# Attention block: the next item's first score matmuls and exponentials issued ahead of the current item's gate matmuls, with the gate projection moved to other PSUM banks

A Trainium2 kernel in raw Bass, reviewed for correctness before it was run.

## The reference

~~~python
import numpy as np
import jax
import jax.numpy as jnp
def _softmax(x, axis=-1):
    return jax.nn.softmax(x, axis=axis)
def _gelu(x):
    return jax.nn.gelu(x, approximate=True)
def _silu(x):
    return jax.nn.silu(x)
def _sigmoid(x):
    return jax.nn.sigmoid(x)
def _layernorm(x, axis=-1, eps=1e-5):
    m = jnp.mean(x, axis=axis, keepdims=True)
    v = jnp.var(x, axis=axis, keepdims=True)
    return (x - m) / jnp.sqrt(v + eps)
def _scatter_add(tgt, idx, src, axis=0):
    return tgt.at[idx].add(src)
def _segment_sum(src, seg, n):
    return jax.ops.segment_sum(src, seg, n)
kernel_name = 'mk_early_fusion_d1_tok_img512_eceded'
def setup_inputs(seed: int = 0):
    np.random.seed(seed)
    _w = jnp.asarray
    def _rec_inputs():
        import jax
        import jax.numpy as jnp
        _rk = jax.random.key(seed)
        x = (-0.000356955 + 1 * jax.random.normal(jax.random.fold_in(_rk, 1), (32, 3, 224, 224), jnp.float32))
        txt = (0.0185972 + 1.43333 * jax.random.normal(jax.random.fold_in(_rk, 2), (32, 77, 512), jnp.float32))
        return x, txt
    x, txt = _rec_inputs()
    def _L0_tok_setup():
        import jax, jax.numpy as jnp
        import numpy as np
        key = jax.random.key(seed)
        k1, k2, k3 = jax.random.split(key, 3)
        B, C, H, W = (128, 3, 224, 224)
        E, p = (512, 16)
        K = C * p * p
        img = jax.random.normal(k1, (B, C, H, W), dtype=jnp.float32)
        w = jax.random.normal(k2, (E, K), dtype=jnp.float32) * (1.0 / np.sqrt(K))
        b = jax.random.normal(k3, (E,), dtype=jnp.float32)
        return {'img': img, 'w': w, 'b': b, 'patch_size': p}
    _L0_tok_all = _L0_tok_setup()
    _L0_tok_in = {k: v for k, v in _L0_tok_all.items() if k in ('w', 'b', )}
    del _L0_tok_all
    def _L0_attn_setup():
        import jax, jax.numpy as jnp
        import numpy as np
        B, T, DIM = (4, 2048, 512)
        H = 8
        HD = DIM // H
        ALPHA = 100.0
        EPS = 1e-10
        key = jax.random.key(seed)
        k1, k2, k3, k4 = jax.random.split(key, 4)
        x = jax.random.normal(k1, (B, T, DIM), dtype=jnp.float32)
        W_qkv = jax.random.normal(k2, (DIM, 2 * DIM), dtype=jnp.float32) * DIM ** (-0.5)
        W_proj = jax.random.normal(k3, (DIM, DIM), dtype=jnp.float32) * DIM ** (-0.5)
        b_proj = jax.random.normal(k4, (DIM,), dtype=jnp.float32) * 0.01
        return {'x': x, 'W_qkv': W_qkv, 'W_proj': W_proj, 'b_proj': b_proj}
    _L0_attn_all = _L0_attn_setup()
    _L0_attn_in = {k: v for k, v in _L0_attn_all.items() if k in ('W_qkv', 'W_proj', 'b_proj', )}
    del _L0_attn_all
    def _L0_ffn_setup():
        import jax, jax.numpy as jnp
        import numpy as np
        B, S, D, F, E = (8, 4096, 512, 2048, 8)
        INIT_LAMBDA = 0.2
        LN_EPS = 1e-05
        LN_MERGE = 0.03
        key = jax.random.key(seed)
        ks = jax.random.split(key, 12)
        n = lambda k, shp, s=1.0: jax.random.normal(k, shp, dtype=jnp.float32) * s
        return {'hidden_states': n(ks[0], (B, S, D)), 'gfc1_w': n(ks[1], (D, D), 0.01), 'gfc1_b': jnp.zeros((D,), jnp.float32), 'gfc2_w': n(ks[2], (E, D), 0.01), 'gfc2_b': jnp.full((E,), INIT_LAMBDA, dtype=jnp.float32), 'W1': n(ks[3], (F, D), 0.02), 'b1': jnp.zeros((F,), jnp.float32), 'W2': n(ks[4], (D, F), 0.02), 'b2': jnp.zeros((D,), jnp.float32), 'ln_g': jnp.ones((D,), jnp.float32), 'ln_b': jnp.zeros((D,), jnp.float32), 'tv_W1': n(ks[5], (E, F, D), 0.02), 'tv_b1': n(ks[6], (E, F), 0.02), 'tv_W2': n(ks[7], (E, D, F), 0.02), 'tv_b2': n(ks[8], (E, D), 0.02), 'tv_ln_g': n(ks[9], (E, D), 0.02), 'tv_ln_b': n(ks[10], (E, D), 0.02)}
    _L0_ffn_all = _L0_ffn_setup()
    _L0_ffn_in = {k: v for k, v in _L0_ffn_all.items() if k in ('gfc1_w', 'gfc1_b', 'gfc2_w', 'gfc2_b', 'W1', 'b1', 'W2', 'b2', 'ln_g', 'ln_b', 'tv_W1', 'tv_b1', 'tv_W2', 'tv_b2', 'tv_ln_g', 'tv_ln_b', )}
    del _L0_ffn_all
    return {
        "x": x,
        "txt": txt,
        "L0_tok_w": _L0_tok_in["w"],
        "L0_tok_b": _L0_tok_in["b"],
        "L0_attn_W_qkv": _L0_attn_in["W_qkv"],
        "L0_attn_W_proj": _L0_attn_in["W_proj"],
        "L0_attn_b_proj": _L0_attn_in["b_proj"],
        "L0_ffn_gfc1_w": _L0_ffn_in["gfc1_w"],
        "L0_ffn_gfc1_b": _L0_ffn_in["gfc1_b"],
        "L0_ffn_gfc2_w": _L0_ffn_in["gfc2_w"],
        "L0_ffn_gfc2_b": _L0_ffn_in["gfc2_b"],
        "L0_ffn_W1": _L0_ffn_in["W1"],
        "L0_ffn_b1": _L0_ffn_in["b1"],
        "L0_ffn_W2": _L0_ffn_in["W2"],
        "L0_ffn_b2": _L0_ffn_in["b2"],
        "L0_ffn_ln_g": _L0_ffn_in["ln_g"],
        "L0_ffn_ln_b": _L0_ffn_in["ln_b"],
        "L0_ffn_tv_W1": _L0_ffn_in["tv_W1"],
        "L0_ffn_tv_b1": _L0_ffn_in["tv_b1"],
        "L0_ffn_tv_W2": _L0_ffn_in["tv_W2"],
        "L0_ffn_tv_b2": _L0_ffn_in["tv_b2"],
        "L0_ffn_tv_ln_g": _L0_ffn_in["tv_ln_g"],
        "L0_ffn_tv_ln_b": _L0_ffn_in["tv_ln_b"],
    }
def reference(x, txt, L0_tok_w, L0_tok_b, L0_attn_W_qkv, L0_attn_W_proj, L0_attn_b_proj, L0_ffn_gfc1_w, L0_ffn_gfc1_b, L0_ffn_gfc2_w, L0_ffn_gfc2_b, L0_ffn_W1, L0_ffn_b1, L0_ffn_W2, L0_ffn_b2, L0_ffn_ln_g, L0_ffn_ln_b, L0_ffn_tv_W1, L0_ffn_tv_b1, L0_ffn_tv_W2, L0_ffn_tv_b2, L0_ffn_tv_ln_g, L0_ffn_tv_ln_b):
    import jax
    import jax.numpy as jnp
    def _L0_tok_ref(img, w, b, patch_size):
        import jax, jax.numpy as jnp
        import numpy as np
        B, C, H, W = img.shape
        p = patch_size
        Hp, Wp = (H // p, W // p)
        S = Hp * Wp
        patches = img.reshape(B, C, Hp, p, Wp, p)
        patches = patches.transpose(0, 2, 4, 1, 3, 5).reshape(B, S, C * p * p)
        out = jnp.einsum('bsk,ek->bse', patches, w) + b
        return out
    def _L0_attn_ref(x, W_qkv, W_proj, b_proj):
        import jax, jax.numpy as jnp
        import numpy as np
        B, T, DIM = (4, 2048, 512)
        H = 8
        HD = DIM // H
        ALPHA = 100.0
        EPS = 1e-10
        b, t, dim = x.shape
        qkv = x @ W_qkv
        qkv = qkv.reshape(b, t, HD, 2, H)
        qk = jnp.transpose(qkv[:, :, :, 0, :], (0, 3, 1, 2))
        v = jnp.transpose(qkv[:, :, :, 1, :], (0, 3, 1, 2))
        q = qk
        qsq = jnp.sum(q * q, axis=-1)
        dots = jnp.einsum('bhtd,bhsd->bhts', q, q)
        score = -(qsq[..., :, None] + qsq[..., None, :] - 2.0 * dots)
        a = jnp.sqrt(jnp.sum(q * q, axis=(2, 3), keepdims=True))
        x_norm = jnp.sqrt(jnp.sum(x * x, axis=-1))
        bmax = jnp.max(x_norm, axis=1).reshape(b, 1, 1, 1)
        scale = 1.0 / (a * bmax + EPS)
        attn = jax.nn.softmax(ALPHA * score * scale, axis=-1)
        out = jnp.einsum('bhts,bhsd->bhtd', attn, v)
        out = jnp.transpose(out, (0, 2, 1, 3)).reshape(b, t, dim)
        return out @ W_proj + b_proj
    def _L0_ffn_ref(hidden_states, gfc1_w, gfc1_b, gfc2_w, gfc2_b, W1, b1, W2, b2, ln_g, ln_b, tv_W1, tv_b1, tv_W2, tv_b2, tv_ln_g, tv_ln_b):
        import jax, jax.numpy as jnp
        import numpy as np
        B, S, D, F, E = (8, 4096, 512, 2048, 8)
        INIT_LAMBDA = 0.2
        LN_EPS = 1e-05
        LN_MERGE = 0.03
        x = hidden_states
        gh = jax.nn.relu(jnp.einsum('bsd,hd->bsh', x, gfc1_w) + gfc1_b)
        g = (jnp.einsum('bsh,eh->bse', gh, gfc2_w) + gfc2_b).mean(axis=1)
        W1m = W1 + jnp.einsum('be,efd->bfd', g, tv_W1)
        b1m = b1 + g @ tv_b1
        W2m = W2 + jnp.einsum('be,edf->bdf', g, tv_W2)
        b2m = b2 + g @ tv_b2
        lng = ln_g + LN_MERGE * (tv_ln_g - ln_g).sum(axis=0)
        lnb = ln_b + LN_MERGE * (tv_ln_b - ln_b).sum(axis=0)
        h = jax.nn.relu(jnp.einsum('bsd,bfd->bsf', x, W1m) + b1m[:, None, :])
        out = jnp.einsum('bsf,bdf->bsd', h, W2m) + b2m[:, None, :]
        res = x + out
        mu = res.mean(axis=-1, keepdims=True)
        var = res.var(axis=-1, keepdims=True)
        return (res - mu) * jax.lax.rsqrt(var + LN_EPS) * lng + lnb
    h = _L0_tok_ref(x, L0_tok_w, L0_tok_b, 16)
    h = jnp.concatenate([h, txt], axis=1)
    h = h + _L0_attn_ref(_layernorm(h, axis=-1), L0_attn_W_qkv, L0_attn_W_proj, L0_attn_b_proj)
    h = h + _L0_ffn_ref(_layernorm(h, axis=-1), L0_ffn_gfc1_w, L0_ffn_gfc1_b, L0_ffn_gfc2_w, L0_ffn_gfc2_b, L0_ffn_W1, L0_ffn_b1, L0_ffn_W2, L0_ffn_b2, L0_ffn_ln_g, L0_ffn_ln_b, L0_ffn_tv_W1, L0_ffn_tv_b1, L0_ffn_tv_W2, L0_ffn_tv_b2, L0_ffn_tv_ln_g, L0_ffn_tv_ln_b)
    return h
_drawn_inputs = setup_inputs
def setup_inputs(seed=0):
    import zlib
    import numpy as np
    out = dict(_drawn_inputs(seed))
    spreads = {'L0_ffn_gfc1_b': (0.0, 0.8),
     'L0_ffn_gfc2_b': (0.20000000298023224, 0.6),
     'L0_ffn_b1': (0.0, 0.363),
     'L0_ffn_b2': (0.0, 0.271),
     'L0_ffn_ln_g': (1.0, 0.2),
     'L0_ffn_ln_b': (0.0, 0.1)}
    factors = {'L0_attn_b_proj': 8.0,
     'L0_ffn_gfc1_w': 5.319,
     'L0_ffn_gfc2_w': 4.337,
     'L0_ffn_tv_b1': 8.0,
     'L0_ffn_tv_b2': 8.0,
     'L0_ffn_tv_ln_g': 60.037,
     'L0_ffn_tv_ln_b': 64.0}
    for name, (base, spread) in spreads.items():
        noise = np.random.default_rng([zlib.crc32(name.encode()), seed]).standard_normal(out[name].shape)
        drawn = base * np.exp(spread * noise) if base else spread * noise
        out[name] = jnp.asarray(drawn.astype(out[name].dtype))
    for name, factor in factors.items():
        out[name] = (out[name] * factor).astype(out[name].dtype)
    return out
~~~

## The kernel before

This version passed the check below.

Parts that the change does not touch are left out, as marked.

~~~python
from contextlib import ExitStack
import concourse.bass as bass
from concourse import mybir
F32 = mybir.dt.float32
F32R = mybir.dt.float32r
ALU = mybir.AluOpType
ACT = mybir.ActivationFunctionType
AX = mybir.AxisListType
P = 128
PATCH = 16
ALPHA = 100.0
ATTN_EPS = 1e-10
LN_EPS = 1e-5
LN_MERGE = 0.03
GROUP = 8
STRIPE = P // GROUP
class Chain:
    def __init__(self, eng, sem, turn=0, per_turn=0):
        self.eng, self.sem, self.turn, self.per_turn, self.n = eng, sem, turn, per_turn, 0
    def done(self, ins):
        ins.then_inc(self.sem, 1)
        self.n += 1
# ... lines 23 to 28 left out
def early_fusion(nc, x, txt, tok_w, tok_b, w_qkv, w_proj, b_proj, gfc1_w, gfc1_b, gfc2_w, gfc2_b,
                 W1, b1, W2, b2, ln_g, ln_b, tv_W1, tv_b1, tv_W2, tv_b2, tv_ln_g, tv_ln_b, out):
    B, C, IMG, _ = x.shape
    HP = IMG // PATCH
    NPATCH = HP * HP
    S = NPATCH + txt.shape[1]
    SE = S + S % 2
    D = tok_w.shape[0]
    DC = D // P
    HEADS, HD = 8, 64
    E, F, _ = tv_W1.shape
    CI = C * PATCH
    HALF = HP // 2
    TILES = [(0, HALF * HP), (HALF * HP, HALF * HP), (NPATCH, S - NPATCH)]
    NT = len(TILES)
    CHUNKS = F // P
    GROUPS = B // GROUP
    TURNS = B // 2
    def scratch(name, shape, dtype=F32):
        return nc.dram_tensor(name, shape, dtype, kind="Internal").ap()
    h2_dram = scratch("h2_scratch", (B, S, D))
    x2_dram = scratch("x2_scratch", (B, P, 2, DC, SE))
    gh_dram = scratch("gh_scratch", (B, P, DC))
    w1_dram = scratch("w1_scratch", (2, F, D))
# ... lines 53 to 56 left out
    with ExitStack() as whole:
        in_use = []
        def sem(name):
            in_use.append(nc.alloc_semaphore(name))
# ... lines 61 to 67 left out
        ps = whole.enter_context(nc.psum_tensor("ps", [P, 8, 512], F32))
        ident = whole.enter_context(nc.sbuf_tensor("ident", [P, P], F32))
        norm_gain = whole.enter_context(nc.sbuf_tensor("norm_gain", [P, D], F32))
# ... lines 71 to 73 left out
def prepare_and_attend(env):
# ... lines 75 to 78 left out
    S, SE, D, DC, HEADS, HD, E, F, CI, HP, HALF, TILES, NT, TURNS, C, IMG = [env[k] for k in (
        "S SE D DC HEADS HD E F CI HP HALF TILES NT TURNS C IMG").split()]
    PAIRS_J = PATCH // 2
    PIECE = D * F // P // TURNS
    with ExitStack() as scope:
        def sb(name, shape, dt=F32):
            return scope.enter_context(nc.sbuf_tensor(name, shape, dt))
# ... lines 86 to 88 left out
        norm_bias = sb("norm_bias", [P, D])
        gate_bias = sb("gate_bias", [P, DC])
        ones = sb("ones", [P, P])
        wq = sb("wq", [P, 2, DC, D], F32R)
        wv = sb("wv", [P, 2, DC, D], F32R)
        wp = sb("wp", [P, 2, DC, D], F32R)
        wg = sb("wg", [P, 2, DC, D], F32R)
        with ExitStack() as inner:
            def sbi(name, shape, dt=F32):
                return inner.enter_context(nc.sbuf_tensor(name, shape, dt))
# ... lines 99 to 108 left out
            with nc.Block() as block:
                @block.sync
                def _(sp):
# ... lines 112 to 115 left out
                    for dst, src in ((tok_bias, tok_b), (proj_bias, b_proj), (norm_gain, ln_g), (norm_bias, ln_b)):
                        sp.dma_start(dst[:], src.partition_broadcast(P)).then_inc(ld_rows, 16)
                    with nc.allow_non_contiguous_dma(reason="512 bias values, once"):
                        sp.dma_start(gate_bias[:], gfc1_b.rearrange("(c p) -> p c", p=P)).then_inc(ld_rows, 16)
                    sp.dma_start(tv_norm[:], tv_ln_g.rearrange("e d -> (e d)").partition_broadcast(P)
                                 .rearrange("p (e d) -> p e d", e=E)).then_inc(ld_tvg, 16)
# ... lines 122 to 152 left out
                def _(dve):
# ... lines 154 to 162 left out
                    for dc in range(DC):
                        dve.wait_ge(prep_pe, PAIRS_J + dc + 1)
                        split([wg[:, k, dc, :] for k in range(2)], ps[:, dc, :])
                    dve.wait_ge(ld_qkv, 16)
                    for dc in range(DC):
# ... lines 168 to 187 left out
        rows = [sb(f"rows{p}", [P, NT, D]) for p in range(2)]
        xT = [sb(f"xT{p}", [P, 2, DC, SE], F32R) for p in range(2)]
        v = [sb(f"v{p}", [P, NT, HEADS, P]) for p in range(2)]
        q_keys = sb("q_keys", [P, HEADS, SE])
        q_queries = sb("q_queries", [P, HEADS, SE])
        squared = sb("squared", [P, HEADS // 2, SE])
        pick_squares = sb("pick_squares", [P, 2])
        raw_base = sb("raw_base", [P, PIECE])
        base_high = sb("base_high", [P, PIECE], F32R)
        base_low = sb("base_low", [P, PIECE], F32R)
        PROBS = 4
        probs = sb("probs", [P, PROBS, NT, SE])
        denoms = sb("denoms", [P, 2, SE])
        inv_denoms = sb("inv_denoms", [P, 2, SE])
        attn = sb("attn", [P, 2, SE])
        stats = [sb(f"stats{p}", [P, NT, 6]) for p in range(2)]
        moments = [sb(f"moments{p}", [P, NT, 2]) for p in range(2)]
# ... lines 205 to 213 left out
        inv = [sb(f"inv{p}", [P, HEADS]) for p in range(2)]
        exp_scale = [sb(f"exp_scale{p}", [P, HEADS]) for p in range(2)]
        neg_scale = [sb(f"neg_scale{p}", [P, HEADS]) for p in range(2)]
        exp_bias = [sb(f"exp_bias{p}", [P, NT, HEADS]) for p in range(2)]
        gate_sum = [sb(f"gate_sum{p}", [P, DC]) for p in range(2)]
        patch_ld = pair("patch_ld")
        txt_ld, h_free, xT_free, h2_out, x2_out = pair("txt_ld"), pair("h_free"), pair("xT_free"), pair("h2_out"), pair("x2_out")
        init = sem("init")
        tok_mm, x1T_mm, v_mm, qsq_mm, a_mm = pair("tok_mm"), pair("x1T_mm"), pair("v_mm"), pair("qsq_mm"), pair("a_mm")
        qT_mm, score_mm, pv_mm, proj_mm = pair("qT_mm"), pair("score_mm"), pair("pv_mm"), pair("proj_mm")
        x2T_mm, gate_mm = pair("x2T_mm"), pair("gate_mm")
        var1, var2, std1, std2 = pair("var1"), pair("var2"), pair("std1"), pair("std2")
        x1_ready, x2_ready, top_ready, top_done = pair("x1_ready"), pair("x2_ready"), pair("top_ready"), pair("top_done")
        x1T_high, x1T_low, aT_high, aT_low = pair("x1T_high"), pair("x1T_low"), pair("aT_high"), pair("aT_low")
        x2T_high, x2T_low = pair("x2T_high"), pair("x2T_low")
        v_copied, qsq_ready, roots = pair("v_copied"), pair("qsq_ready"), pair("roots")
        scales, keys_ready, queries_ready, exp_done = pair("scales"), pair("keys_ready"), pair("queries_ready"), pair("exp_done")
        denoms_ready, divided, biased, h2_biased, gate_done = (
            pair("denoms_ready"), pair("divided"), pair("biased"), pair("h2_biased"), pair("gate_done"))
        first_dve, unit_dve = sem("first_dve"), pair("unit_dve")
        squares_ready = pair("squares_ready")
        stats_done, idle = sem("stats_done"), sem("idle")
        base_ld, base_rounded, base_split, base_out = sem("base_ld"), sem("base_rounded"), sem("base_split"), sem("base_out")
        base_src = [w.rearrange("(p r) c -> p (r c)", p=P) for w in (W1, W2)]
        base_dst = [w.rearrange("k (p r) c -> k p (r c)", p=P) for w in (w1_dram, w2_dram)]
        x_view = x.rearrange("b c (hp i) w -> b c i hp w", i=PATCH)
        TOK_BANKS = [7, 6]
        X1T_BANKS = [5, 6, 7]
        QT_BANKS = [5, 6, 0, 1]
        V_BANKS = [6, 4, 5]
        QSQ_BANK, A_BANK = 1, 0
        PV_BANKS = [2, 3, 4]
        PROJ_BANKS = X2T_BANKS = [7, 2, 3]
        HP2 = HEADS // 2
        def half(hd):
            return slice(0, HD) if hd % 2 == 0 else slice(HD, P)
        def other(hd):
            return half(hd + 1)
        with nc.Block() as block:
            def units(eng, unit):
                with eng.Fori(0, TURNS - 1) as i:
                    unit(i, 0, i, True, True)
                    unit(i, 1, i + 1, True, True)
                unit(TURNS - 1, 0, TURNS - 1, True, False)
                unit(TURNS - 1, 1, TURNS, False, False)
            @block.sync
            def _(sp):
                def load_patches(b, t):
                    for shift in range(2):
                        for c in range(C):
                            at = shift * CI + c * PATCH
                            sp.dma_start(patches[t][at:at + PATCH, :, 0:IMG - shift],
                                         x_view[b, c][:, HALF * t:HALF * (t + 1), shift:IMG]).then_inc(patch_ld[t], 16)
                def load_txt(b, p):
                    sp.dma_start(h[p][0:TILES[2][1], 2, :], txt[b]).then_inc(txt_ld[p], 16)
                def unit(i, p, j, has_next, has_second):
                    sp.dma_start(raw_base[:], base_src[p][:, bass.ts(i, PIECE)]).then_inc(base_ld, 16)
                    if has_second:
# ... lines 272 to 286 left out
                    sp.wait_ge(x2T_low[p], NT * i + NT)
                    sp.wait_ge(gate_done[p], DC * i + 2 * DC)
                    stand(sp, idle)
                    sp.dma_start(x2_dram[2 * i + p], xT[p][:].bitcast(F32)).then_inc(x2_out[p], 16)
# ... lines 291 to 306 left out
            def _(pool):
                def begin(i, p):
# ... lines 309 to 313 left out
                    for t, (at, n) in enumerate(TILES):
                        nc.gpsimd.tensor_tensor(h[p][0:n, t, :], h[p][0:n, t, :], proj_bias[0:n, :],
                                                ALU.add).then_inc(biased[p], 1)
                def unit(i, p, j, has_next, has_second):
                    pool.wait_ge(base_ld, 32 * i + 16 * p + 16)
                    stand(pool, idle)
# ... lines 320 to 335 left out
            def _(pe):
                PARTS = ((0, 0), (1, 0), (0, 1))
                def rows_out(dst, w, p, cols):
# ... lines 339 to 342 left out
                    return m
                def columns_out(dst, w, p, chunk):
                    for n, (wk, xk) in enumerate(PARTS):
                        for dc in range(DC):
# ... lines 347 to 356 left out
                def tokens(i, p, before=None, between=None):
                    for t in range(2):
                        if t and between is not None:
                            sums_of_squares(*between)
                        if before is not None:
                            if t == 0:
                                pe.wait_ge(x2T_low[p], NT * before[0] + 1)
                            else:
                                pe.wait_ge(v_copied[1 - p], NT * before[1] + 1)
                        pe.wait_ge(patch_ld[t], 2 * C * 16 * (2 * i + p + 1))
                        if t and before is None and p:
                            pe.wait_ge(v_copied[0], 1)
                        for jj in range(PAIRS_J):
                            m = pe.matmul(ps[0:TILES[t][1], TOK_BANKS[t], :], patches[t][:, :, 2 * jj:IMG:PATCH],
                                          tok_wT[:, jj, :], start=(jj == 0), stop=(jj == PAIRS_J - 1))
                        m.then_inc(tok_mm[p], 1)
                def queries(i, p):
                    pe.wait_ge(x1T_low[p], NT * i + NT)
                    for k in range(HP2):
                        columns_out(ps[:, QT_BANKS[k], 0:SE], wq, p, k).then_inc(qT_mm[p], 1)
                def values(i, p):
                    pe.wait_ge(squares_ready[p], HP2 * i + 2)
                    for t, (at, n) in enumerate(TILES):
                        rows_out(ps[0:n, V_BANKS[t], :], wv, p, slice(at, at + n)).then_inc(v_mm[p], 1)
                def squares(i, p):
                    pe.wait_ge(squares_ready[p], HP2 * i + HP2)
                    for t, (at, n) in enumerate(TILES):
                        for k in range(HP2):
                            m = pe.matmul(ps[0:n, QSQ_BANK, t * HEADS + 2 * k:t * HEADS + 2 * k + 2],
                                          squared[:, k, at:at + n], pick_squares[:], start=True, stop=True)
                    m.then_inc(qsq_mm[p], 1)
                def sums_of_squares(i, p):
                    pe.wait_ge(qsq_ready[p], NT * i + NT)
                    for t, (at, n) in enumerate(TILES):
                        m = pe.matmul(ps[:, A_BANK, 0:HEADS], ones[0:n, :], qsq[p][0:n, t, :], start=(t == 0), stop=(t == NT - 1))
                    m.then_inc(a_mm[p], 1)
                def attend(i, p, following=None):
                    pe.wait_ge(keys_ready[p], HEADS * i + HEADS)
                    pe.wait_ge(gate_done[1 - p], DC * i + DC * (1 + p) - 2)
                    def scores(hd, s):
                        at, n = TILES[s]
                        k = NT * hd + s
                        if k >= 2:
                            pe.wait_ge(exp_done[p], NT * HEADS * i + k - 1)
                        pe.matmul(ps[0:n, k % 2, 0:SE], q_keys[:, hd, at:at + n], q_queries[:, hd, :],
                                  start=True, stop=True).then_inc(score_mm[p], 1)
                    def weighted(hd, s):
                        at, n = TILES[s]
                        pe.wait_ge(exp_done[p], NT * HEADS * i + NT * hd + s + 1)
                        if s == 0 and hd >= 3:
                            pe.wait_ge(divided[p], HEADS * i + hd - 2)
                        m = pe.matmul(ps[:, PV_BANKS[hd % 3], 0:SE], v[p][0:n, s, hd, :], probs[0:n, hd % PROBS, s, :],
                                      start=(s == 0), stop=(s == NT - 1))
                        if s == NT - 1:
                            m.then_inc(pv_mm[p], 1)
                    for s in range(NT):
                        scores(0, s)
                    pe.wait_ge(v_copied[p], NT * i + NT)
                    pe.wait_ge(gate_done[1 - p], DC * i + DC * (1 + p))
                    for hd in range(HEADS):
                        for s in range(NT):
                            if hd + 1 < HEADS:
                                scores(hd + 1, s)
                            weighted(hd, s)
                        if hd == 3 and following is not None:
                            turn_rows(*following, x1_ready, x1T_mm, X1T_BANKS)
                def project(i, p):
                    pe.wait_ge(aT_low[p], HP2 * i + HP2)
                    for t, (at, n) in enumerate(TILES):
                        rows_out(ps[0:n, PROJ_BANKS[t], :], wp, p, slice(at, at + n)).then_inc(proj_mm[p], 1)
                def gates(i, p, j=None):
                    pe.wait_ge(x2T_low[p], NT * i + NT)
                    if j is not None:
                        pe.wait_ge(roots[1 - p], 2 * j + 2)
                    for m in range(DC):
                        columns_out(ps[:, m, 0:SE], wg, p, m).then_inc(gate_mm[p], 1)
                def unit(i, p, j, has_next, has_second):
                    o = 1 - p
                    attend(i, p, (j, o) if has_next else None)
                    if has_next:
                        queries(j, o)
                    project(i, p)
                    if has_next:
                        values(j, o)
                    turn_rows(i, p, x2_ready, x2T_mm, X2T_BANKS)
                    if has_next:
                        squares(j, o)
                    if has_second:
                        tokens(i + 1, p, before=(i, j), between=(j, o))
                    elif has_next:
                        sums_of_squares(j, o)
                    gates(i, p, j if has_next else None)
                pe.wait_ge(init, 4)
                tokens(0, 0)
                turn_rows(0, 0, x1_ready, x1T_mm, X1T_BANKS)
                queries(0, 0)
                values(0, 0)
                squares(0, 0)
                tokens(0, 1, between=(0, 0))
                pe.wait_ge(roots[0], 2)
                units(pe, unit)
            @block.scalar
            def _(act):
                def root_of_variance(i, p, var, std_sem):
                    act.wait_ge(var[p], i + 1)
                    nc.scalar.activation(std[p][:], var_eps[p][:], ACT.Sqrt).then_inc(std_sem[p], 1)
                def high_part(i, p, mm, signal, banks):
                    for t, (at, n) in enumerate(TILES):
                        act.wait_ge(mm[p], NT * i + t + 1)
                        nc.scalar.copy(xT[p][:, 0, :, at:at + n],
                                       ps[:, banks[t], 0:DC * n].rearrange("p (c n) -> p c n", c=DC)).then_inc(signal[p], 1)
                def turned_queries(i, p, pairs):
                    for k in pairs:
                        act.wait_ge(qT_mm[p], HP2 * i + k + 1)
                        for hd in (2 * k, 2 * k + 1):
                            src = ps[half(hd), QT_BANKS[k], 0:SE]
                            nc.scalar.copy(q_queries[half(hd), hd, :], src).then_inc(queries_ready[p], 1)
                            nc.scalar.activation(q_queries[other(hd), hd, :], src, ACT.Square).then_inc(queries_ready[p], 1)
                        nc.scalar.activation(squared[:, k, :], ps[:, QT_BANKS[k], 0:SE], ACT.Square)\
                            .then_inc(squares_ready[p], 1)
                def softmax_roots(i, p):
                    act.wait_ge(a_mm[p], i + 1)
                    nc.scalar.activation(root_a[p][:], ps[:, A_BANK, 0:HEADS], ACT.Sqrt).then_inc(roots[p], 1)
                    act.wait_ge(top_done[p], i + 1)
                    nc.scalar.activation(root_b[p][:], top_all[p][:], ACT.Sqrt, scale=float(D)).then_inc(roots[p], 1)
                def attend(i, p, following=None):
                    act.wait_ge(scales[p], NT * i + NT)
                    def copy_denominators(k):
                        for hd in (2 * k, 2 * k + 1):
                            act.wait_ge(pv_mm[p], HEADS * i + hd + 1)
                            nc.scalar.copy(denoms[half(hd), k % 2, :], ps[other(hd), PV_BANKS[hd % 3], 0:SE])\
                                .then_inc(denoms_ready[p], 1)
                    def high_of_pair(k):
                        act.wait_ge(divided[p], HEADS * i + 2 * k + 2)
                        nc.scalar.copy(xT[p][:, 0, k, 0:S], attn[:, k % 2, 0:S]).then_inc(aT_high[p], 1)
                    for hd in range(HEADS):
                        if hd >= PROBS:
                            act.wait_ge(pv_mm[p], HEADS * i + hd - PROBS + 1)
                        for s, (at, n) in enumerate(TILES):
                            k = NT * hd + s
                            act.wait_ge(score_mm[p], NT * HEADS * i + k + 1)
                            nc.scalar.activation(probs[0:n, hd % PROBS, s, :], ps[0:n, k % 2, 0:SE], ACT.Exp,
                                                 bias=exp_bias[p][0:n, s, hd:hd + 1],
                                                 scale=exp_scale[p][0:n, hd:hd + 1]).then_inc(exp_done[p], 1)
                        if hd >= 2 and hd % 2 == 0:
                            copy_denominators((hd - 2) // 2)
                        if hd == 5 and following is not None:
                            act.wait_ge(xT_free[1 - p], following[0] + 1)
                            high_part(*following, x1T_mm, x1T_high, X1T_BANKS)
                        if hd >= 4 and hd % 2 == 0:
                            high_of_pair((hd - 4) // 2)
                    high_of_pair(HP2 - 2)
                    copy_denominators(HP2 - 1)
                    high_of_pair(HP2 - 1)
                def gate_sums(i, p):
                    for m in range(DC):
                        act.wait_ge(gate_mm[p], DC * i + m + 1)
                        nc.scalar.activation(ps[:, m, 0:S], ps[:, m, 0:S], ACT.Relu, bias=gate_bias[:, m:m + 1],
                                             accum_out=gate_sum[p][:, m:m + 1]).then_inc(gate_done[p], 1)
                def unit(i, p, j, has_next, has_second):
                    o = 1 - p
                    attend(i, p, (j, o) if has_next else None)
                    if has_next:
                        turned_queries(j, o, range(HP2))
                    root_of_variance(i, p, var2, std2)
                    high_part(i, p, x2T_mm, x2T_high, X2T_BANKS)
                    if has_next:
                        softmax_roots(j, o)
                    if has_second:
                        root_of_variance(i + 1, p, var1, std1)
                    gate_sums(i, p)
                for p in range(2):
                    act.sem_inc(gate_done[p], DC)
                root_of_variance(0, 0, var1, std1)
                act.wait_ge(xT_free[0], 1)
                high_part(0, 0, x1T_mm, x1T_high, X1T_BANKS)
                turned_queries(0, 0, range(HP2))
                softmax_roots(0, 0)
                root_of_variance(0, 1, var1, std1)
                units(act, unit)
            @block.vector
            def _(dve):
                for p in range(2):
                    dve.memset(moments[p][:], 0.0).then_inc(stats_done, 1)
                    dve.memset(qsq[p][:], 0.0).then_inc(stats_done, 1)
                    dve.memset(xT[p][:, :, :, S:SE].bitcast(F32), 0.0).then_inc(stats_done, 1)
                dve.memset(pick_squares[0:HD, 0:1], 1.0).then_inc(stats_done, 1)
                dve.memset(pick_squares[0:HD, 1:2], 0.0).then_inc(stats_done, 1)
                dve.memset(pick_squares[HD:P, 0:1], 0.0).then_inc(stats_done, 1)
                dve.memset(pick_squares[HD:P, 1:2], 1.0).then_inc(stats_done, 1)
                dve.memset(q_keys[:], -0.5).then_inc(init, 1)
                dve.wait_ge(stats_done, 10)
                dve.engine_nop().then_inc(init, 1)
                def own(mine):
                    def statistics(p, var):
                        for t, (at, n) in enumerate(TILES):
                            mine.done(dve.bn_stats(stats[p][0:n, t, :], h[p][0:n, t, :]))
                        mine.settle()
                        stand(dve, idle)
                        for t, (at, n) in enumerate(TILES):
                            mine.done(dve.bn_aggr(moments[p][0:n, t, :], stats[p][0:n, t, :]))
# ... lines 558 to 588 left out
                    def keys(i, p, pairs):
                        for hd in range(2 * pairs[0], 2 * pairs[-1] + 2):
                            dve.wait_ge(queries_ready[p], 2 * HEADS * i + 2 * hd + 1)
                            dve.tensor_copy(q_keys[half(hd), hd, :], q_queries[half(hd), hd, :]).then_inc(keys_ready[p], 1)
                    def copy_values(i, p):
                        for t, (at, n) in enumerate(TILES):
# ... lines 595 to 597 left out
                            mine.done(dve.tensor_copy(dst[:, :, 0, 0, :], src[:, :, 0, :]))
                            dve.tensor_copy(dst[:, :, 1, 1, :], src[:, :, 1, :]).then_inc(v_copied[p], 1)
                    def copy_squares(i, p):
                        dve.wait_ge(qsq_mm[p], i + 1)
# ... lines 602 to 604 left out
                    def softmax_scales(i, p):
                        dve.wait_ge(roots[p], 2 * i + 2)
                        mine.done(dve.tensor_scalar(inv[p][:], root_a[p][:], root_b[p][:, 0:1], ATTN_EPS, ALU.mult, ALU.add))
                        mine.settle()
                        mine.done(dve.reciprocal(inv[p][:], inv[p][:]))
                        mine.settle()
                        mine.done(dve.tensor_scalar(exp_scale[p][:], inv[p][:], 2.0 * ALPHA, None, ALU.mult))
                        mine.done(dve.tensor_scalar(neg_scale[p][:], inv[p][:], -ALPHA, None, ALU.mult))
                        mine.settle()
                        for t in range(NT):
                            dve.tensor_tensor(exp_bias[p][:, t, :], qsq[p][:, t, :], neg_scale[p][:],
                                              ALU.mult).then_inc(scales[p], 1)
                    def divide(i, p, following=None):
                        def low_of_pair(k):
# ... lines 619 to 621 left out
                        for k in range(HP2):
# ... lines 623 to 625 left out
                            for hd in (2 * k, 2 * k + 1):
                                dve.tensor_tensor(attn[half(hd), k % 2, :], ps[half(hd), PV_BANKS[hd % 3], 0:SE],
                                                  inv_denoms[half(hd), k % 2, :], ALU.mult).then_inc(divided[p], 1)
                            if k:
# ... lines 630 to 653 left out
                first_norm(0, 1)
                def unit(i, p, j, has_next, has_second):
                    o = 1 - p
                    mine = Chain(dve, unit_dve[p], i, DVE_PER_UNIT)
                    (token_statistics, first_norm, low_part, keys, copy_values, copy_squares, softmax_scales, divide,
                     residual, normalise) = own(mine)
                    divide(i, p, (j, o) if has_next else None)
                    if has_next:
                        keys(j, o, range(HP2))
                    residual(i, p)
                    normalise(i, p, std2, x2_ready)
                    if has_next:
                        copy_values(j, o)
                    low_part(i, p, x2T_high, x2T_low, X2T_BANKS)
                    if has_next:
                        copy_squares(j, o)
                        softmax_scales(j, o)
# ... lines 671 to 675 left out
DVE_PER_UNIT = 32
def mix_and_feed_forward(env):
# ... lines 678 to 681 left out
    S, SE, D, DC, E, F, B, TILES, NT, CHUNKS, GROUPS = [env[k] for k in (
        "S SE D DC E F B TILES NT CHUNKS GROUPS").split()]
    MERGE_BANKS = 8
    QUARTERS = 4
    J1 = P // STRIPE // QUARTERS
    J2 = D // STRIPE // QUARTERS
    with ExitStack() as scope:
        def sb(name, shape, dt=F32):
            return scope.enter_context(nc.sbuf_tensor(name, shape, dt))
        pick1 = sb("pick1", [P, STRIPE, GROUP], F32R)
        pick2 = sb("pick2", [P, STRIPE, GROUP], F32R)
        with ExitStack() as inner:
            def sbi(name, shape, dt=F32):
                return inner.enter_context(nc.sbuf_tensor(name, shape, dt))
# ... lines 696 to 719 left out
            with nc.Block() as block:
# ... lines 721 to 737 left out
                def _(pe):
# ... lines 739 to 744 left out
                    for k, (w, r, rows) in enumerate(((rep1, row1, P), (rep2, row2, P), (gfc2T, gate_row, E))):
                        for m in range(DC):
                            lhs = w[:, m, :] if k == 2 else w[:, m, :, :].rearrange("p a b -> p (a b)")
                            pe.matmul(ps[0:rows, 1 + k, 0:B], lhs, hidden[:, :, m], start=(m == 0), stop=False)
                        lhs = r[:] if k == 2 else r[:].rearrange("p a b -> p (a b)")
                        t = pe.matmul(ps[0:rows, 1 + k, 0:B], lhs, tokens[:], start=False, stop=True)
                    t.then_inc(mix_pe, 1)
                    pe.wait_ge(gates_ready, 1)
                    for c in range(CHUNKS):
                        pe.matmul(ps[:, 4, c * B:(c + 1) * B], tvb1[:, c * P:(c + 1) * P], ge[:], start=True, stop=True)
                    for c in range(DC):
                        t = pe.matmul(ps[:, 5, c * B:(c + 1) * B], tvb2[:, c * P:(c + 1) * P], ge[:], start=True, stop=True)
                    t.then_inc(mix_pe, 1)
                @block.vector
                def _(dve):
# ... lines 760 to 788 left out
                    for n in range(GROUPS):
                        for bk, bias, own, cs in ((4, bias1, own1, CHUNKS), (5, bias2, own2, DC)):
                            mine.done(dve.tensor_tensor(
                                bias[:, n], ps[:, bk, 0:cs * B].rearrange("p (c b) -> p c b", b=B)[:, :, n * GROUP:(n + 1) * GROUP],
                                own[:].unsqueeze(2).to_broadcast([P, cs, GROUP]), ALU.add))
                    mine.settle()
# ... lines 795 to 797 left out
        w2 = sb("w2", [P, 2, D, GROUP], F32R)
        x2 = sb("x2", [P, GROUP, 2, DC, SE], F32R)
        acc = sb("acc", [P, GROUP, DC, S])
        HIDDEN_SLOTS = 4
        hid = sb("hid", [P, HIDDEN_SLOTS, 2, SE], F32R)
        tv = [sb(f"tv{k}", [P, E * D // 4]) for k in range(QUARTERS)]
        base1 = sb("base1", [P, J1, D], F32R)
# ... lines 805 to 835 left out
        with nc.Block() as block:
            @block.sync
            def _(sp):
# ... lines 839 to 870 left out
                def group(g, last=False):
                    with sp.Fori(0, CHUNKS - 1) as c:
                        chunk(g * CHUNKS + c, c, c + 1)
                    chunk(g * CHUNKS + CHUNKS - 1, CHUNKS - 1, None if last else 0)
                    if not last:
                        sp.dma_start(gates[:], gate_dram[g + 1]).then_inc(gates_ld, 16)
# ... lines 877 to 913 left out
                with sp.Fori(0, GROUPS - 1) as g:
                    group(g)
                group(GROUPS - 1, last=True)
                for k in range(2):
                    sp.wait_ge(y_out[k], 16 * NT * (GROUP // 2) * GROUPS + 16 * NT)
            @block.tensor
            def _(pe):
                def merge1(turn, g):
                    pe.wait_ge(base1_ld, 64 * turn + 64)
                    for k in range(MERGE_BANKS):
# ... lines 924 to 931 left out
                        for hh in range(2):
                            dc = 2 * half + hh
                            for j in range(J1):
                                pe.matmul(dst[:, hh, :, j, :], base1[rows, j, dc * P:(dc + 1) * P],
                                          pick1[rows], start=True, stop=False)
                                at = j * D + dc * P
                                m = pe.matmul(dst[:, hh, :, j, :], tv[quarter][:, at:at + P], gates[:, 0, :],
                                              start=False, stop=True)
                        m.then_inc(merge1_mm, 1)
                def merge2(turn):
# ... lines 942 to 979 left out
                with pe.Fori(0, GROUPS) as g:
# ... lines 981 to 996 left out
                    for b in range(GROUP):
                        pe.wait_ge(added, 2 * GROUP * CHUNKS * g + 2 * GROUP * CHUNKS + (2 * GROUP if b else 2))
                        for t, (at, n) in enumerate(TILES):
                            if NT * b + t >= 8:
# ... lines 1001 to 1006 left out
            def _(act):
                act.sem_inc(scaled, NT * GROUP)
                def scale_rows(g, b):
                    for t, (at, n) in enumerate(TILES):
# ... lines 1011 to 1013 left out
                        nc.scalar.activation(y[0:n, t, :], ps[0:n, turned_bank(b, t), :], ACT.Copy,
                                             scale=rstd[b % 2][0:n, t:t + 1]).then_inc(scaled, 1)
                with act.Fori(0, GROUPS) as g:
                    act.wait_ge(bias_ld, 32 * g + 32)
                    stand(act, ff_idle)
                    with act.Fori(0, CHUNKS) as c:
# ... lines 1020 to 1027 left out
                        for b in range(GROUP):
                            units = ps[:, 4 + b % 4, 0:SE]
                            act.wait_ge(ff1_mm, GROUP * turn + b + 1)
                            nc.scalar.activation(units, units, ACT.Relu, bias=bias1[:, bass.ds(c, 1), b]).then_inc(relu_done, 1)
                            act.wait_ge(relu_done, GROUP * turn + b + 1)
                            nc.scalar.copy(hid[:, b % HIDDEN_SLOTS, 0, :], units).then_inc(hid_high, 1)
# ... lines 1034 to 1128 left out
PER_DVE = 56
def merged1(ps, bank):
    return ps[:, bank, :].rearrange("p (h f jb) -> p h f jb", h=2, f=STRIPE)
def w1_part(w1, part, quarter, half):
    span = P // STRIPE * GROUP
    width = span // 4
    return w1[:, part, 2 * half:2 * half + 2].rearrange("p h (f j) b -> p h f (j b)", f=STRIPE)[
        :, :, :, quarter * width:(quarter + 1) * width]
def merged2(ps, bank):
    return ps[:, bank, :].rearrange("p (d jb) -> p d jb", d=STRIPE)
def w2_part(w2, part, k):
    return w2[:, part].rearrange("p (d j) b -> p d (j b)", d=STRIPE)[:, :, k * 4 * GROUP:(k + 1) * 4 * GROUP]
_INS = ['x', 'txt', 'L0_tok_w', 'L0_tok_b', 'L0_attn_W_qkv', 'L0_attn_W_proj', 'L0_attn_b_proj', 'L0_ffn_gfc1_w', 'L0_ffn_gfc1_b', 'L0_ffn_gfc2_w', 'L0_ffn_gfc2_b', 'L0_ffn_W1', 'L0_ffn_b1', 'L0_ffn_W2', 'L0_ffn_b2', 'L0_ffn_ln_g', 'L0_ffn_ln_b', 'L0_ffn_tv_W1', 'L0_ffn_tv_b1', 'L0_ffn_tv_W2', 'L0_ffn_tv_b2', 'L0_ffn_tv_ln_g', 'L0_ffn_tv_ln_b']
_OUT = (32, 273, 512)
def kernel(**inputs):
# ... lines 1144 to 1149 left out
    for name in _INS:
        a = _np.ascontiguousarray(inputs[name])
        arrays[f"in_{name}"] = a
        args.append(nc.dram_tensor(f"in_{name}", a.shape, _mybir.dt.from_np(a.dtype), kind="ExternalInput").ap())
    args.append(nc.dram_tensor("out_0", _OUT, _mybir.dt.float32, kind="ExternalOutput").ap())
# ... lines 1155 to 1158 left out
~~~

## The change

The change overlaps the hand-over between two batch items. The first two score tiles of head 0 of the next item are computed on the tensor engine before the current item's gate projection, and the scalar engine takes their exponentials before the gate sums. To allow this, the gate outputs move from PSUM banks 0-3 to banks 2-5, which leaves banks 0 and 1 to the scores. `attend` then starts at the third score tile, and the waits follow the new bank owners.

~~~diff
--- before.py
+++ after.py
@@ -241,8 +241,9 @@
         X1T_BANKS = [5, 6, 7]
         QT_BANKS = [5, 6, 0, 1]
         V_BANKS = [6, 4, 5]
         QSQ_BANK, A_BANK = 1, 0
+        GATE_BANKS = [2, 3, 4, 5]
         PV_BANKS = [2, 3, 4]
         PROJ_BANKS = X2T_BANKS = [7, 2, 3]
         HP2 = HEADS // 2
         def half(hd):
@@ -389,18 +390,21 @@
                     pe.wait_ge(qsq_ready[p], NT * i + NT)
                     for t, (at, n) in enumerate(TILES):
                         m = pe.matmul(ps[:, A_BANK, 0:HEADS], ones[0:n, :], qsq[p][0:n, t, :], start=(t == 0), stop=(t == NT - 1))
                     m.then_inc(a_mm[p], 1)
+                def scores(i, p, hd, s):
+                    at, n = TILES[s]
+                    k = NT * hd + s
+                    if k >= 2:
+                        pe.wait_ge(exp_done[p], NT * HEADS * i + k - 1)
+                    pe.matmul(ps[0:n, k % 2, 0:SE], q_keys[:, hd, at:at + n], q_queries[:, hd, :],
+                              start=True, stop=True).then_inc(score_mm[p], 1)
+                def first_scores(i, p):
+                    pe.wait_ge(keys_ready[p], HEADS * i + HEADS)
+                    pe.wait_ge(roots[p], 2 * i + 2)
+                    scores(i, p, 0, 0)
+                    scores(i, p, 0, 1)
                 def attend(i, p, following=None):
-                    pe.wait_ge(keys_ready[p], HEADS * i + HEADS)
-                    pe.wait_ge(gate_done[1 - p], DC * i + DC * (1 + p) - 2)
-                    def scores(hd, s):
-                        at, n = TILES[s]
-                        k = NT * hd + s
-                        if k >= 2:
-                            pe.wait_ge(exp_done[p], NT * HEADS * i + k - 1)
-                        pe.matmul(ps[0:n, k % 2, 0:SE], q_keys[:, hd, at:at + n], q_queries[:, hd, :],
-                                  start=True, stop=True).then_inc(score_mm[p], 1)
                     def weighted(hd, s):
                         at, n = TILES[s]
                         pe.wait_ge(exp_done[p], NT * HEADS * i + NT * hd + s + 1)
                         if s == 0 and hd >= 3:
@@ -408,16 +412,15 @@
                         m = pe.matmul(ps[:, PV_BANKS[hd % 3], 0:SE], v[p][0:n, s, hd, :], probs[0:n, hd % PROBS, s, :],
                                       start=(s == 0), stop=(s == NT - 1))
                         if s == NT - 1:
                             m.then_inc(pv_mm[p], 1)
-                    for s in range(NT):
-                        scores(0, s)
+                    scores(i, p, 0, 2)
                     pe.wait_ge(v_copied[p], NT * i + NT)
                     pe.wait_ge(gate_done[1 - p], DC * i + DC * (1 + p))
                     for hd in range(HEADS):
                         for s in range(NT):
                             if hd + 1 < HEADS:
-                                scores(hd + 1, s)
+                                scores(i, p, hd + 1, s)
                             weighted(hd, s)
                         if hd == 3 and following is not None:
                             turn_rows(*following, x1_ready, x1T_mm, X1T_BANKS)
                 def project(i, p):
@@ -426,11 +429,11 @@
                         rows_out(ps[0:n, PROJ_BANKS[t], :], wp, p, slice(at, at + n)).then_inc(proj_mm[p], 1)
                 def gates(i, p, j=None):
                     pe.wait_ge(x2T_low[p], NT * i + NT)
                     if j is not None:
-                        pe.wait_ge(roots[1 - p], 2 * j + 2)
+                        pe.wait_ge(v_copied[1 - p], NT * j + NT)
                     for m in range(DC):
-                        columns_out(ps[:, m, 0:SE], wg, p, m).then_inc(gate_mm[p], 1)
+                        columns_out(ps[:, GATE_BANKS[m], 0:SE], wg, p, m).then_inc(gate_mm[p], 1)
                 def unit(i, p, j, has_next, has_second):
                     o = 1 - p
                     attend(i, p, (j, o) if has_next else None)
                     if has_next:
@@ -444,17 +447,19 @@
                     if has_second:
                         tokens(i + 1, p, before=(i, j), between=(j, o))
                     elif has_next:
                         sums_of_squares(j, o)
+                    if has_next:
+                        first_scores(j, o)
                     gates(i, p, j if has_next else None)
                 pe.wait_ge(init, 4)
                 tokens(0, 0)
                 turn_rows(0, 0, x1_ready, x1T_mm, X1T_BANKS)
                 queries(0, 0)
                 values(0, 0)
                 squares(0, 0)
                 tokens(0, 1, between=(0, 0))
-                pe.wait_ge(roots[0], 2)
+                first_scores(0, 0)
                 units(pe, unit)
             @block.scalar
             def _(act):
                 def root_of_variance(i, p, var, std_sem):
@@ -478,10 +483,20 @@
                     act.wait_ge(a_mm[p], i + 1)
                     nc.scalar.activation(root_a[p][:], ps[:, A_BANK, 0:HEADS], ACT.Sqrt).then_inc(roots[p], 1)
                     act.wait_ge(top_done[p], i + 1)
                     nc.scalar.activation(root_b[p][:], top_all[p][:], ACT.Sqrt, scale=float(D)).then_inc(roots[p], 1)
+                def exponentials(i, p, hd, tiles):
+                    for s in tiles:
+                        n = TILES[s][1]
+                        k = NT * hd + s
+                        act.wait_ge(score_mm[p], NT * HEADS * i + k + 1)
+                        nc.scalar.activation(probs[0:n, hd % PROBS, s, :], ps[0:n, k % 2, 0:SE], ACT.Exp,
+                                             bias=exp_bias[p][0:n, s, hd:hd + 1],
+                                             scale=exp_scale[p][0:n, hd:hd + 1]).then_inc(exp_done[p], 1)
+                def first_exponentials(i, p):
+                    act.wait_ge(scales[p], NT * i + NT)
+                    exponentials(i, p, 0, (0, 1))
                 def attend(i, p, following=None):
-                    act.wait_ge(scales[p], NT * i + NT)
                     def copy_denominators(k):
                         for hd in (2 * k, 2 * k + 1):
                             act.wait_ge(pv_mm[p], HEADS * i + hd + 1)
                             nc.scalar.copy(denoms[half(hd), k % 2, :], ps[other(hd), PV_BANKS[hd % 3], 0:SE])\
@@ -491,14 +506,9 @@
                         nc.scalar.copy(xT[p][:, 0, k, 0:S], attn[:, k % 2, 0:S]).then_inc(aT_high[p], 1)
                     for hd in range(HEADS):
                         if hd >= PROBS:
                             act.wait_ge(pv_mm[p], HEADS * i + hd - PROBS + 1)
-                        for s, (at, n) in enumerate(TILES):
-                            k = NT * hd + s
-                            act.wait_ge(score_mm[p], NT * HEADS * i + k + 1)
-                            nc.scalar.activation(probs[0:n, hd % PROBS, s, :], ps[0:n, k % 2, 0:SE], ACT.Exp,
-                                                 bias=exp_bias[p][0:n, s, hd:hd + 1],
-                                                 scale=exp_scale[p][0:n, hd:hd + 1]).then_inc(exp_done[p], 1)
+                        exponentials(i, p, hd, (2,) if hd == 0 else range(NT))
                         if hd >= 2 and hd % 2 == 0:
                             copy_denominators((hd - 2) // 2)
                         if hd == 5 and following is not None:
                             act.wait_ge(xT_free[1 - p], following[0] + 1)
@@ -510,9 +520,10 @@
                     high_of_pair(HP2 - 1)
                 def gate_sums(i, p):
                     for m in range(DC):
                         act.wait_ge(gate_mm[p], DC * i + m + 1)
-                        nc.scalar.activation(ps[:, m, 0:S], ps[:, m, 0:S], ACT.Relu, bias=gate_bias[:, m:m + 1],
+                        bank = ps[:, GATE_BANKS[m], 0:S]
+                        nc.scalar.activation(bank, bank, ACT.Relu, bias=gate_bias[:, m:m + 1],
                                              accum_out=gate_sum[p][:, m:m + 1]).then_inc(gate_done[p], 1)
                 def unit(i, p, j, has_next, has_second):
                     o = 1 - p
                     attend(i, p, (j, o) if has_next else None)
@@ -523,8 +534,10 @@
                     if has_next:
                         softmax_roots(j, o)
                     if has_second:
                         root_of_variance(i + 1, p, var1, std1)
+                    if has_next:
+                        first_exponentials(j, o)
                     gate_sums(i, p)
                 for p in range(2):
                     act.sem_inc(gate_done[p], DC)
                 root_of_variance(0, 0, var1, std1)
@@ -532,8 +545,9 @@
                 high_part(0, 0, x1T_mm, x1T_high, X1T_BANKS)
                 turned_queries(0, 0, range(HP2))
                 softmax_roots(0, 0)
                 root_of_variance(0, 1, var1, std1)
+                first_exponentials(0, 0)
                 units(act, unit)
             @block.vector
             def _(dve):
                 for p in range(2):
~~~

## The check

The check is the build for the chip, then a run in the instruction-level simulator with its race detector on. The run must end, and the outputs must be finite and agree with the reference within bounds. The ways it can end:

A. it passes
B. a data race: two accesses to the same memory (SBUF, PSUM or DRAM) that nothing orders, a PSUM bank conflict among them
C. a semaphore race: a wait that different increments can meet, or an increment or clear that is not ordered with a wait and can change what the wait sees
D. deadlock or hang: instructions wait on each other for ever, whether the build finds the cycle, the simulator stops, or the run times out
E. NaN or inf turns up in an output or on the way
F. wrong values: finite, but they differ from the reference by more than the check allows
G. a read of memory that was never written or still holds another tile's data, or an access out of bounds
H. the build refuses the kernel: no space, an operand or instruction that the hardware rules do not allow, or a check of the builder such as low-precision accumulation
I. the chip stops the program with an error

## The review, before the run

Notation: unit (i,p) is the current item, and (j,o) with o = 1-p is the next one.

**Banks 0 and 1, early scores.** Before `first_scores(j, o)`, bank 0 held query chunk 2 and then the A sums. Bank 1 held query chunk 3 and then the squares.
- The scalar engine's reads of the query chunks are closed by `pe.wait_ge(squares_ready[p], HP2 * i + HP2)` in `squares`.
- The vector engine's read of bank 1 is closed by the `qsq_ready` wait in `sums_of_squares`. That call runs earlier in the same PE stream, either inside `tokens` or on the `elif` path.
- The read of bank 0 into `root_a` is closed by `pe.wait_ge(roots[p], 2 * i + 2)`.
- The gates no longer touch these banks, so dropping the `gate_done ... - 2` wait is sound.

**Banks 2-5, gates.**
- Banks 2 and 3 last held x2T tiles 1 and 2. `x2T_low[p] >= NT*i+NT` covers the vector reads, and the scalar reads come before them.
- Banks 4 and 5 last held value tiles 1 and 2 of (j,o), since `V_BANKS = [6, 4, 5]`. The new `v_copied[1 - p] >= NT * j + NT` covers all three tiles. The uncounted first copy of each tile precedes the counted one on the same in-order engine.
- Older users are closed too. PV bank 4 is closed by `aT_low` in `project`, x1T bank 5 by `x1T_low` in `queries`, and query bank 5 by the `squares_ready` wait in `values`.
- In the last unit `j` is None. No values were issued there, and the older users of banks 4 and 5 were already awaited in `attend` and `project`.

**After the gates.** The next `attend` issues only `scores(i, p, 0, 2)`, in bank 0, before `gate_done[1 - p] >= DC*i + DC*(1+p)`. PV banks 2-4 and x1T bank 5 are written after that wait. With the initial `sem_inc` of 4, p=1 needs 4i+8 = 4 + 4(i+1), and p=0 needs 4i+4 = 4 + 4i. Both name exactly the preceding unit's four sums. `gate_sums` uses the same `GATE_BANKS[m]` as the matmuls.

**Score and exponential counts.** Each item has 24 of each. Two scores and two exponentials come early. Tile 2 follows in `attend`, then 21 more. Score k=2 reuses bank 0 and waits `exp_done >= 24i+1`; k=3 waits for 24i+2. The scalar engine takes `(2,)` for head 0 and all tiles for later heads, so none is repeated or skipped. The prologue has a matching `first_scores(0, 0)` and `first_exponentials(0, 0)`. Unit (TURNS-1,1) issues neither for a successor.

**`probs`.** The early exponentials write slot 0, last read by head 4 of (i,p). `copy_denominators(HP2 - 1)` has already waited `pv_mm[p] >= 8i+8`, so every weighted matmul of that item is done.

**`q_keys`, `q_queries`.** Both are single buffers. They are rewritten only after the scalar engine saw all 24 `score_mm` of (i,p). `keys_ready >= 8j+8` covers the key copies. The squared half of the last head is not covered by that wait, but it is covered by the earlier `squares_ready` wait on PE.

**`exp_bias`, `exp_scale`.** The `scales` wait moved into `first_exponentials`, ahead of every use on the same engine. The `settle()` before the bias products orders the scale as well.

**Deadlock.** This place deserves the least trust, because the scalar engine now waits for `scales` and `score_mm` before `gate_sums`.
- The chain is PE `sums_of_squares`, scalar `softmax_roots`, vector `softmax_scales`, scalar `first_exponentials`. PE scores need only keys and roots. Nothing visible in that chain needs `gate_done(i,p)`.
- Vector work on `token_statistics(i+1,p)` already had to finish before `gate_sums`, through `root_of_variance(i + 1, p, var1, std1)`. PE already ran `tokens` before `gates`. So hidden DMA ordering gains no new kind of dependency.

**Shapes and numerics.** The same matmuls and activations run on the same operands. Only the order and the banks differ. Each gate output is 274 fp32 values, within a 512-value bank, and every score matmul starts and stops its own group.

Chances: A 93%, B 3%, C 0.5%, D 2%, E 0.3%, F 0.6%, G 0.2%, H 0.3%, I 0.1%.
Forecast: A

## The result

The version passed the check.

## Which parts matter

Each of these was run through the same check:

- the change without its part at lines 430 to 448 (from `pe.wait_ge(roots[1 - p], 2 * j + 2)`) of the kernel before: deadlocked ("DeadlockException: Deadlock detected! / simulate(): machine quiescent with 17 timeline(s) still parked — deadlock: /   core 0 I-1307: parked on DeviceAcquire { device: Engine { engine: PE, component: WAIT_STAGE }, role: OTHER, parts: DeviceParts { mask: 65535, mode: 0 } }")

## Why

**The early work must be paired.** The scalar engine's `first_exponentials(j, o)` waits for scores 0 and 1 of the next item. The tensor engine must issue them before the point where it waits for an exponential.

The full change does this with `first_scores(j, o)` ahead of `gates`. `attend` then opens with `scores(i, p, 0, 2)`, which waits for `exp_done` of 24i+1.

**The run with a part left out decides this place.** The part at lines 430 to 448 holds the new wait in `gates`, the bank list in the gate matmul and the call of `first_scores` in `unit`. The prologue's `first_scores(0, 0)` lies outside it and stays.

Without the part, item (0,0) can run. In unit (0,0) the scalar engine reaches `first_exponentials(0, 1)` and waits for `score_mm[1]` of at least 1. It stands before its `gate_sums`.

The tensor engine passes the gates, which do not wait on `gate_done`, and enters `attend(0, 1)`. Its first instruction there is the score of k=2, behind `exp_done[1] >= 1`. Scores 0 and 1 of that item are issued nowhere, so only this matmul and those behind it could raise `score_mm[1]`, and only the blocked exponential and those behind it could raise `exp_done[1]`.

The run ended in a deadlock; the message shows an instruction parked on acquiring the wait stage of the tensor engine (PE). The message does not name the semaphore, so that match comes from the code.

**Banks 0 and 1.** Bank 0 holds the A sums before score 0, and `pe.wait_ge(roots[p], 2 * i + 2)` puts the scalar read of them first. Bank 1 holds the squares before score 1, and the `qsq_ready` wait in `sums_of_squares` covers the vector read.

Dropping the `roots` wait would leave score 0 unordered with the read into `root_a`. Keeping the gates in banks 0 to 3 would let them land on scores not yet read. Neither slip was run alone.

**Banks 2 to 5.** Gate matmuls follow `x2T_low[p] >= NT*i+NT`, which covers banks 2 and 3. Where there is a next item they also follow `v_copied[1 - p] >= NT*j+NT`, which covers value tiles 1 and 2 in banks 4 and 5.

On the vector engine `copy_values(j, o)` is also called before `low_part(i, p, ...)`, so the `x2T_low` wait already comes after the copies. Whether the `v_copied` wait is needed by itself was not run.

After the gates, banks 2 to 5 are next written behind `gate_done[1 - p] >= DC*i + DC*(1+p)`. With the opening `sem_inc` of 4 that names all four sums of the preceding unit; in unit (0,0), which has none before it, the opening 4 alone meets the wait.

**No cycle in the full version.** The scalar engine now waits for `scales` and `score_mm` before `gate_sums`. `softmax_roots` stands earlier on its own stream. The early scores need only `keys_ready` and `roots`. No visible step of that chain waits for the current item's gate sums.

**What is not settled.** The failed run took out the wait, the bank list and the call together and stopped before `gate_sums`. It therefore says nothing about the banks. In that build the gate matmuls write banks 0 to 3 while `gate_sums` would read 2 to 5, but by the code the stop came before that read. For the banks, only the pass of the whole change and the reading above speak.

## On a chip

The Trainium skill's PSUM page says that two engines touching one bank in the same 32-partition quadrant at once raise an error and can spoil data, so the bank hand-overs above must also hold under real timing; by the code each has a semaphore wait. No run on a chip is shown, and no timing either, so the gain from the overlap is open.

## The review in hindsight

The forecast was right. The deciding steps were the bank-by-bank closure and the count of scores against exponentials: two early, tile 2 in `attend`, then 21 more, with "Unit (TURNS-1,1) issues neither for a successor".

The review gave least trust to the scalar engine waiting for `scales` and `score_mm` before `gate_sums`. The run without the part that holds the `first_scores` call in `unit` deadlocked, and by the code at that hand-over.

One argument was looser than needed. On deadlock it argued from `token_statistics` and from `tokens` preceding `gates`, and did not follow the vector engine's order up to `softmax_scales`. The visible vector `unit` calls `softmax_scales(j, o)` after `copy_values`, `low_part` and `copy_squares`, and the producers of those steps on the other two engines come before their gate work. Following that order would have tied `scales` more directly to work ahead of the gates; the producer of `top_done` is not shown, but the scalar engine waited for it before `gate_sums` in the kernel before as well.

## What to carry to other kernels

When the start of the next item's work is moved ahead of the current item's tail, check that both the producing and the consuming engine issue it early, in the prologue and in every unit that has a successor. Here the run deadlocked in which `attend` already skipped scores 0 and 1 while `unit` did not issue them early. Count the early, the remaining and the final trips against each wait. When outputs move to other PSUM banks, list the last reader of every new bank and the next writer after it, and name the wait for each.
